# Third batch handed over from raw fp32 to split fp32r halfway through its contraction, with the first pair's work reordered on ACT, DVE and PE, and the adapter-id load changed

A Trainium2 kernel in raw Bass, reviewed for correctness before it was run.

## The reference

~~~python
import numpy as np
import jax
import jax.numpy as jnp
def _softmax(x, axis=-1):
    return jax.nn.softmax(x, axis=axis)
def _gelu(x):
    return jax.nn.gelu(x, approximate=True)
def _silu(x):
    return jax.nn.silu(x)
def _sigmoid(x):
    return jax.nn.sigmoid(x)
def _layernorm(x, axis=-1, eps=1e-05):
    m = jnp.mean(x, axis=axis, keepdims=True)
    v = jnp.var(x, axis=axis, keepdims=True)
    return (x - m) / jnp.sqrt(v + eps)
def _scatter_add(tgt, idx, src, axis=0):
    return tgt.at[idx].add(src)
def _segment_sum(src, seg, n):
    return jax.ops.segment_sum(src, seg, n)
kernel_name = 'mk_adaln_ffn_d1_seqx_r8_a91e5d'
def setup_inputs(seed: int=0):
    np.random.seed(seed)
    _w = jnp.asarray
    def _rec_inputs():
        import jax
        import jax.numpy as jnp
        _rk = jax.random.key(seed)
        x = -7.109e-05 + 0.9999 * jax.random.normal(jax.random.fold_in(_rk, 1), (8, 128, 512), jnp.float32)
        _lenS = 128 - jax.random.randint(jax.random.fold_in(_rk, 7), (8,), 0, max(1, 128 // 4) + 1, jnp.int32)
        _lenS2 = 128 - jax.random.randint(jax.random.fold_in(_rk, 8), (8,), 0, max(1, 128 // 4) + 1, jnp.int32)
        itok_B_1_14 = jax.random.randint(jax.random.fold_in(_rk, 11), (8,), 1, 15, jnp.int32)
        return (x, itok_B_1_14)
    x, itok_B_1_14 = _rec_inputs()
    def _L0_cond_setup():
        import jax, jax.numpy as jnp
        import numpy as np
        B, S, D_IN = (8, 256, 512)
        A, D_OUT = (16, 512)
        key = jax.random.key(seed)
        k1, k2, k3 = jax.random.split(key, 3)
        x = jax.random.normal(k1, (B, S, D_IN), dtype=jnp.float32)
        weight = jax.random.normal(k2, (A, D_OUT, D_IN), dtype=jnp.float32) * 0.02
        adapter_ids = jax.random.randint(k3, (B,), 0, A, dtype=jnp.int64)
        return {'x': x, 'weight': weight, 'adapter_ids': adapter_ids}
    _L0_cond_all = _L0_cond_setup()
    _L0_cond_in = {k: v for k, v in _L0_cond_all.items() if k in ('weight',)}
    del _L0_cond_all
    def _L0_ffn_setup():
        import jax, jax.numpy as jnp
        import numpy as np
        IMAGE_START_POS = 34
        Q_START = IMAGE_START_POS + 72 + 1
        Q_END = -1
        LORA_ALPHA = 32
        LORA_RANK = 16
        SCALING = LORA_ALPHA / LORA_RANK
        key = jax.random.key(seed)
        ks = jax.random.split(key, 7)
        B_, S, D, O, E, R = (4, 256, 512, 512, 8, LORA_RANK)
        s = 0.02
        return {'x': jax.random.normal(ks[0], (B_, S, D), jnp.float32), 'W': jax.random.normal(ks[1], (O, D), jnp.float32) * s, 'b': jax.random.normal(ks[2], (O,), jnp.float32) * s, 'A': jax.random.normal(ks[3], (E, R, D), jnp.float32) * s, 'B': jax.random.normal(ks[4], (E, O, R), jnp.float32) * s, 'router_W': jax.random.normal(ks[5], (E, D), jnp.float32) * s, 'router_b': jax.random.normal(ks[6], (E,), jnp.float32) * s}
    _L0_ffn_all = _L0_ffn_setup()
    _L0_ffn_in = {k: v for k, v in _L0_ffn_all.items() if k in ('W', 'b', 'A', 'B', 'router_W', 'router_b')}
    del _L0_ffn_all
    return {'x': x, 'itok_B_1_14': itok_B_1_14, 'L0_cond_weight': _L0_cond_in['weight'], 'L0_ffn_W': _L0_ffn_in['W'], 'L0_ffn_b': _L0_ffn_in['b'], 'L0_ffn_A': _L0_ffn_in['A'], 'L0_ffn_B': _L0_ffn_in['B'], 'L0_ffn_router_W': _L0_ffn_in['router_W'], 'L0_ffn_router_b': _L0_ffn_in['router_b']}
def reference(x, itok_B_1_14, L0_cond_weight, L0_ffn_W, L0_ffn_b, L0_ffn_A, L0_ffn_B, L0_ffn_router_W, L0_ffn_router_b):
    import jax
    import jax.numpy as jnp
    def _L0_cond_ref(x, weight, adapter_ids):
        import jax, jax.numpy as jnp
        import numpy as np
        B, S, D_IN = (8, 256, 512)
        A, D_OUT = (16, 512)
        w = weight[adapter_ids]
        return jnp.einsum('bij,bkj->bik', x, w)
    def _L0_ffn_ref(x, W, b, A, B, router_W, router_b):
        import jax, jax.numpy as jnp
        import numpy as np
        IMAGE_START_POS = 34
        Q_START = IMAGE_START_POS + 72 + 1
        Q_END = -1
        LORA_ALPHA = 32
        LORA_RANK = 16
        SCALING = LORA_ALPHA / LORA_RANK
        x_q = x[:, Q_START:Q_END, :]
        q = x_q.mean(axis=1)
        logits = q @ router_W.T + router_b
        routing = jax.nn.softmax(logits, axis=-1)
        base = x @ W.T + b
        t = jnp.einsum('bsd,erd->bser', x, A)
        lora = jnp.einsum('bser,eor,be->bso', t, B, routing) * SCALING
        return base + lora
    x = x + _L0_ffn_ref(_L0_cond_ref(x, L0_cond_weight, itok_B_1_14), L0_ffn_W, L0_ffn_b, L0_ffn_A, L0_ffn_B, L0_ffn_router_W, L0_ffn_router_b)
    return x
_drawn_inputs = setup_inputs
def setup_inputs(seed=0):
    import zlib
    import numpy as np
    out = dict(_drawn_inputs(seed))
    spreads = {}
    factors = {'L0_ffn_b': 2.909,
     'L0_ffn_A': 4.662,
     'L0_ffn_B': 4.658,
     'L0_ffn_router_W': 8.0,
     'L0_ffn_router_b': 8.0}
    for name, (base, spread) in spreads.items():
        noise = np.random.default_rng([zlib.crc32(name.encode()), seed]).standard_normal(out[name].shape)
        drawn = base * np.exp(spread * noise) if base else spread * noise
        out[name] = jnp.asarray(drawn.astype(out[name].dtype))
    for name, factor in factors.items():
        out[name] = (out[name] * factor).astype(out[name].dtype)
    return out
~~~

## The kernel before

This version passed the check below.

~~~python
from contextlib import ExitStack
import concourse.bass as bass
from concourse import mybir
P = 128
F32 = mybir.dt.float32
F32R = mybir.dt.float32r
BF16 = mybir.dt.bfloat16
ALU = mybir.AluOpType
ACT = mybir.ActivationFunctionType
AX = mybir.AxisListType
Q_START, Q_END = 107, 127
LORA_SCALE = 2.0
CONSTS = 44
def adapter_lora_kernel(nc, xT, ids, wcT, azT, bT, consts, out):
    B, _, C, S = xT.shape
    D = C * P
    NADAPT = wcT.shape[0]
    E = (CONSTS - C) // (C + 1)
    R = P // E
    PAIRS = B // 2
    N2 = 2 * S
    RAW = 3
    WARM_UPS = 9
    assert S == P and C == 4 and B == 8
    with ExitStack() as ctx:
        def sb(name, shape, dt=F32):
            return ctx.enter_context(nc.sbuf_tensor(name, shape, dt))
        def psum(name):
            return ctx.enter_context(nc.psum_tensor(name, [P, D], F32))
        def sem(name):
            return ctx.enter_context(nc.semaphore(name))
        xT_raw = sb("xT_raw", [P, B, C, S])
        wc_raw = sb("wc_raw", [P, B, C, D])
        az_raw = sb("az_raw", [P, C + 1, C, P])
        b_raw = sb("b_raw", [P, D])
        const = sb("const", [P, CONSTS])
        xT_hi = [sb(f"xT_hi{n}", [P, C, S], F32R) for n in range(2)]
        xT_lo = [sb(f"xT_lo{n}", [P, C, S], F32R) for n in range(2)]
        wc_hi = [sb(f"wc_hi{n}", [P, C, D], F32R) for n in range(2)]
        wc_lo = [sb(f"wc_lo{n}", [P, C, D], F32R) for n in range(2)]
        az_hi = sb("az_hi", [P, C + 1, C, P], F32R)
        az_lo = sb("az_lo", [P, C + 1, C, P], F32R)
        b_hi = sb("b_hi", [P, D], F32R)
        b_lo = sb("b_lo", [P, D], F32R)
        ident = sb("ident", [P, P])
        ones = sb("ones", [P, P])
        mask = sb("mask", [P, E])
        warm = sb("warm", [P, D], BF16)
        junk = sb("junk", [P, 1])
        y_sb = sb("y_sb", [P, D])
        yT_hi = [sb(f"yT_hi{n}", [P, C, 2, S], F32R) for n in range(2)]
        yT_lo = [sb(f"yT_lo{n}", [P, C, 2, S], F32R) for n in range(2)]
        q = sb("q", [P, 2, C])
        prod = sb("prod", [P, 2, C, E])
        part = sb("part", [P, 2, E])
        logit = sb("logit", [P, 2, E])
        nmax = sb("nmax", [P, 2])
        expd = sb("expd", [P, 2, E])
        esum = sb("esum", [P, 2])
        rsum = sb("rsum", [P, 2])
        picked = sb("picked", [P, 2, E])
        rout = sb("rout", [P, 2])
        tsT_hi = sb("tsT_hi", [P, 2, S], F32R)
        tsT_lo = sb("tsT_lo", [P, 2, S], F32R)
        o_sb = sb("o_sb", [P, PAIRS, C, 2, S])
        ps_y = psum("ps_y")
        ps_yT = psum("ps_yT")
        ps_t = psum("ps_t")
        ps_l = psum("ps_l")
        ps_o = [psum(f"ps_o{c}") for c in range(C)]
        rw = const[:, 0:C * E]
        rbias = const[:, C * E:C * E + E]
        bias = const[:, C * E + E:CONSTS]
        x_in = [sem(f"x{b}_in") for b in range(B)]
        CHUNKS = [C if b < RAW else 2 for b in range(B)]
        wc_in = [[sem(f"wc{b}_in{n}") for n in range(CHUNKS[b])] for b in range(B)]
        az_in = [sem(f"az{n}_in") for n in range(C + 1)]
        b_in = sem("b_in")
        const_in = sem("const_in")
        stored = [sem(f"stored{g}") for g in range(PAIRS - 1)]
        last_stored = [sem(f"last_stored{c}") for c in range(C)]
        warm_ready = sem("warm_ready")
        ident_zeroed = sem("ident_zeroed")
        ident_ready = sem("ident_ready")
        mask_set = sem("mask_set")
        mask_ready = sem("mask_ready")
        ones_ready = sem("ones_ready")
        az_hi_ready = sem("az_hi_ready")
        az_lo_ready = sem("az_lo_ready")
        b_hi_ready = sem("b_hi_ready")
        b_lo_ready = sem("b_lo_ready")
        xT_hi_ready = sem("xT_hi_ready")
        xT_lo_ready = sem("xT_lo_ready")
        wc_hi_ready = sem("wc_hi_ready")
        wc_lo_ready = sem("wc_lo_ready")
        y_done = sem("y_done")
        y_copied = sem("y_copied")
        yT_done = sem("yT_done")
        yT_hi_ready = sem("yT_hi_ready")
        yT_lo_ready = sem("yT_lo_ready")
        q_ready = sem("q_ready")
        prod_ready = sem("prod_ready")
        part_ready = sem("part_ready")
        logit_done = sem("logit_done")
        logit_ready = sem("logit_ready")
        nmax_ready = sem("nmax_ready")
        exp_ready = sem("exp_ready")
        rsum_ready = sem("rsum_ready")
        rout_ready = sem("rout_ready")
        t_done = sem("t_done")
        tsT_hi_ready = sem("tsT_hi_ready")
        tsT_lo_ready = sem("tsT_lo_ready")
        o_done = [sem(f"o_done{c}") for c in range(C)]
        o_ready = [sem(f"o_ready{c}") for c in range(C)]
        HALF = C // 2
        def flat(t):
            return t.rearrange("p c s -> p (c s)")
        def per_chunk(t):
            return t.rearrange("p (c s) -> p c s", c=C)
        def chunks_of(b, n):
            per = C // CHUNKS[b]
            return slice(per * n, per * (n + 1))
        def halves_split(b, h):
            return 2 * (b - RAW) + h + 1
        block = ctx.enter_context(nc.Block())
        @block.sync
        def _(sp):
            _, a = nc.values_load_multi_w_load_instructions(ids, engines=[mybir.EngineType.SP], min_val=0,
                                                            max_val=NADAPT - 1)
            def load_wc(b):
                for n in range(CHUNKS[b]):
                    sp.dma_start(wc_raw[:, b, chunks_of(b, n), :].rearrange("p c o -> p (c o)"),
                                 wcT[bass.ds(a[b], 1), :, chunks_of(b, n), :].rearrange("a p c o -> (a p) (c o)"))\
                        .then_inc(wc_in[b][n], 16)
            def load_x(b):
                sp.dma_start(xT_raw[:, b], xT[b]).then_inc(x_in[b], 16)
            load_wc(0)
            load_wc(1)
            load_x(2)
            load_wc(2)
            for n in range(2, C + 1):
                sp.dma_start(az_raw[:, n], azT[n]).then_inc(az_in[n], 16)
            sp.dma_start(b_raw[:], bT).then_inc(b_in, 16)
            for b in range(RAW, B):
                load_x(b)
                load_wc(b)
            for g in range(PAIRS - 1):
                for c in range(C):
                    sp.wait_ge(o_ready[c], g + 1)
                sp.dma_start(out[g], o_sb[:, g].rearrange("p c b s -> p c (b s)")).then_inc(stored[g], 16)
            for c in range(C):
                sp.wait_ge(o_ready[c], PAIRS)
                sp.dma_start(out[PAIRS - 1, :, c], o_sb[:, PAIRS - 1, c].rearrange("p b s -> p (b s)"))\
                    .then_inc(last_stored[c], 16)
            for g in range(PAIRS - 1):
                sp.wait_ge(stored[g], 16)
            for c in range(C):
                sp.wait_ge(last_stored[c], 16)
        @block.gpsimd
        def _(pool):
            nc.gpsimd.memset(ident[:], 0.0).then_inc(ident_zeroed, 1)
            nc.gpsimd.memset(mask[:], LORA_SCALE).then_inc(mask_set, 1)
            nc.gpsimd.memset(ones[:], 1.0).then_inc(ones_ready, 1)
            pool.wait_ge(ident_zeroed, 1)
            nc.gpsimd.affine_select(out=ident[:], in_=ident[:], compare_op=ALU.not_equal, fill=1.0, base=0,
                                    pattern=[[-1, P]], channel_multiplier=1).then_inc(ident_ready, 1)
            pool.wait_ge(mask_set, 1)
            nc.gpsimd.affine_select(out=mask[:], in_=mask[:], compare_op=ALU.is_ge, fill=0.0, base=0,
                                    pattern=[[-R, E]], channel_multiplier=1).then_inc(mask_set, 1)
            pool.wait_ge(mask_set, 2)
            nc.gpsimd.affine_select(out=mask[:], in_=mask[:], compare_op=ALU.is_ge, fill=0.0, base=R - 1,
                                    pattern=[[R, E]], channel_multiplier=-1).then_inc(mask_ready, 1)
        @block.scalar
        def _(act):
            copy = nc.scalar.copy
            def hi_az(n):
                act.wait_ge(az_in[n], 16)
                copy(flat(az_hi[:, n]), flat(az_raw[:, n])).then_inc(az_hi_ready, 1)
            def hi_b():
                act.wait_ge(b_in, 16)
                copy(b_hi[:], b_raw[:]).then_inc(b_hi_ready, 1)
            def copy_y(b, bank):
                act.wait_ge(y_done, b + 1)
                copy(y_sb[:], bank[:]).then_inc(y_copied, 1)
            def hi_yT(b):
                act.wait_ge(yT_done, b + 1)
                copy(yT_hi[b // 2 % 2][:, :, b % 2, :], per_chunk(ps_yT[:])).then_inc(yT_hi_ready, 1)
            def hi_x(b):
                act.wait_ge(x_in[b], 16)
                copy(flat(xT_hi[b % 2][:]), flat(xT_raw[:, b])).then_inc(xT_hi_ready, 1)
            def hi_wc(b):
                for h in range(2):
                    act.wait_ge(wc_in[b][h], 16)
                    copy(flat(wc_hi[b % 2][:, chunks_of(b, h), :]), flat(wc_raw[:, b, chunks_of(b, h), :]))\
                        .then_inc(wc_hi_ready, 1)
            def exponent(g):
                act.wait_ge(nmax_ready, g + 1)
                for i in range(2):
                    nc.scalar.activation(expd[:, i, :], logit[:, i, :], ACT.Exp, bias=nmax[:, i:i + 1], scale=1.0,
                                         accum_out=esum[:, i:i + 1]).then_inc(exp_ready, 1)
            def hi_tsT(g):
                act.wait_ge(rout_ready, 2 * g + 2)
                act.wait_ge(t_done, g + 1)
                for i in range(2):
                    nc.scalar.activation(tsT_hi[:, i, :], ps_t[:, i * S:(i + 1) * S], ACT.Copy,
                                         scale=rout[:, i:i + 1]).then_inc(tsT_hi_ready, 1)
            act.dma_start(xT_raw[:, 0], xT[0]).then_inc(x_in[0], 16)
            for n in range(2):
                act.dma_start(az_raw[:, n], azT[n]).then_inc(az_in[n], 16)
            act.dma_start(const[:], consts).then_inc(const_in, 16)
            act.dma_start(xT_raw[:, 1], xT[1]).then_inc(x_in[1], 16)
            act.wait_ge(warm_ready, 1)
            nc.scalar.activation(junk[:], warm[:, 0:1], ACT.Exp)
            hi_az(0)
            hi_az(1)
            copy_y(0, ps_y)
            hi_yT(0)
            copy_y(1, ps_o[3])
            hi_yT(1)
            copy_y(2, ps_y)
            hi_az(2)
            exponent(0)
            hi_az(3)
            hi_b()
            hi_yT(2)
            hi_tsT(0)
            hi_az(4)
            for b in (3, 4):
                hi_x(b)
                hi_wc(b)
            copy_y(3, ps_y)
            hi_yT(3)
            hi_x(5)
            hi_wc(5)
            for g in range(1, PAIRS - 1):
                exponent(g)
                copy_y(2 * g + 2, ps_y)
                hi_tsT(g)
                hi_yT(2 * g + 2)
                if 2 * g + 4 < B:
                    hi_x(2 * g + 4)
                    hi_wc(2 * g + 4)
                copy_y(2 * g + 3, ps_y)
                hi_yT(2 * g + 3)
                if 2 * g + 5 < B:
                    hi_x(2 * g + 5)
                    hi_wc(2 * g + 5)
            exponent(PAIRS - 1)
            hi_tsT(PAIRS - 1)
        @block.vector
        def _(dve):
            tt = nc.vector.tensor_tensor
            stt = nc.vector.scalar_tensor_tensor
            def lo_az(n):
                dve.wait_ge(az_hi_ready, n + 1)
                tt(flat(az_lo[:, n]), flat(az_raw[:, n]), flat(az_hi[:, n]).bitcast(F32), ALU.subtract)\
                    .then_inc(az_lo_ready, 1)
            def lo_b():
                dve.wait_ge(b_hi_ready, 1)
                tt(b_lo[:], b_raw[:], b_hi[:].bitcast(F32), ALU.subtract).then_inc(b_lo_ready, 1)
            def lo_x(b):
                dve.wait_ge(xT_hi_ready, b - RAW + 1)
                tt(flat(xT_lo[b % 2][:]), flat(xT_raw[:, b]), flat(xT_hi[b % 2][:]).bitcast(F32), ALU.subtract)\
                    .then_inc(xT_lo_ready, 1)
            def lo_wc(b):
                for h in range(2):
                    part_h = chunks_of(b, h)
                    dve.wait_ge(wc_hi_ready, halves_split(b, h))
                    tt(flat(wc_lo[b % 2][:, part_h, :]), flat(wc_raw[:, b, part_h, :]),
                       flat(wc_hi[b % 2][:, part_h, :]).bitcast(F32), ALU.subtract).then_inc(wc_lo_ready, 1)
            def lo_yT(b):
                pair, i = b // 2 % 2, b % 2
                dve.wait_ge(yT_hi_ready, b + 1)
                tt(yT_lo[pair][:, :, i, :], per_chunk(ps_yT[:]), yT_hi[pair][:, :, i, :].bitcast(F32),
                   ALU.subtract).then_inc(yT_lo_ready, 1)
                nc.vector.tensor_reduce(q[:, i, :], per_chunk(ps_yT[:])[:, :, Q_START:Q_END], AX.X, ALU.add)\
                    .then_inc(q_ready, 1)
            def router_parts(g):
                dve.wait_ge(q_ready, 2 * g + 2)
                tt(prod[:].rearrange("p b c e -> p (b c) e"),
                   q[:].rearrange("p b c -> p (b c)").unsqueeze(2).to_broadcast([P, 2 * C, E]),
                   rw.unsqueeze(1).to_broadcast([P, 2, C * E]).rearrange("p b (c e) -> p b c e", c=C), ALU.mult)\
                    .then_inc(prod_ready, 1)
                dve.wait_ge(prod_ready, g + 1)
                nc.vector.tensor_reduce(part[:], prod[:].rearrange("p b c e -> p b e c"), AX.X, ALU.add)\
                    .then_inc(part_ready, 1)
            def logits(g):
                dve.wait_ge(logit_done, g + 1)
                stt(out=logit[:], in0=ps_l[:, 0:2 * E].rearrange("p (b e) -> p b e", b=2),
                    scalar=1.0 / (Q_END - Q_START), in1=rbias.unsqueeze(1).to_broadcast([P, 2, E]), op0=ALU.mult,
                    op1=ALU.add).then_inc(logit_ready, 1)
                dve.wait_ge(logit_ready, g + 1)
                nc.vector.tensor_reduce(nmax[:], logit[:], AX.X, ALU.max, negate=True).then_inc(nmax_ready, 1)
            def routing(g):
                dve.wait_ge(exp_ready, 2 * g + 2)
                nc.vector.reciprocal(rsum[:], esum[:]).then_inc(rsum_ready, 1)
                dve.wait_ge(rsum_ready, g + 1)
                for i in range(2):
                    stt(out=picked[:, i, :], in0=expd[:, i, :], scalar=rsum[:, i:i + 1], in1=mask[:], op0=ALU.mult,
                        op1=ALU.mult, accum_out=rout[:, i:i + 1]).then_inc(rout_ready, 1)
            def lo_tsT(g):
                dve.wait_ge(tsT_hi_ready, 2 * g + 2)
                for i in range(2):
                    stt(out=tsT_lo[:, i, :], in0=ps_t[:, i * S:(i + 1) * S], scalar=rout[:, i:i + 1],
                        in1=tsT_hi[:, i, :].bitcast(F32), op0=ALU.mult, op1=ALU.subtract).then_inc(tsT_lo_ready, 1)
            def finish(g, c):
                dve.wait_ge(o_done[c], g + 1)
                stt(out=o_sb[:, g, c], in0=ps_o[c][:, 0:N2].rearrange("p (b s) -> p b s", b=2),
                    scalar=bias[:, c:c + 1], in1=xT_raw[:, 2 * g:2 * g + 2, c, :], op0=ALU.add, op1=ALU.add)\
                    .then_inc(o_ready[c], 1)
            nc.vector.memset(warm[:], 0.0).then_inc(warm_ready, 1)
            lo_az(0)
            lo_az(1)
            lo_yT(0)
            lo_yT(1)
            dve.wait_ge(const_in, 16)
            router_parts(0)
            lo_az(2)
            logits(0)
            lo_az(3)
            dve.wait_ge(mask_ready, 1)
            routing(0)
            lo_b()
            lo_yT(2)
            lo_tsT(0)
            lo_az(4)
            lo_x(3)
            lo_wc(3)
            dve.wait_ge(x_in[0], 16)
            dve.wait_ge(x_in[1], 16)
            for c in range(3):
                finish(0, c)
            lo_x(4)
            lo_wc(4)
            lo_yT(3)
            for g in range(1, PAIRS):
                router_parts(g)
                finish(g - 1, 3)
                if 2 * g + 3 < B:
                    lo_wc(2 * g + 3)
                logits(g)
                if 2 * g + 3 < B:
                    lo_x(2 * g + 3)
                routing(g)
                lo_tsT(g)
                if 2 * g + 2 < B:
                    lo_yT(2 * g + 2)
                if g == 1:
                    dve.wait_ge(x_in[2], 16)
                finish(g, 0)
                finish(g, 1)
                if 2 * g + 4 < B:
                    lo_x(2 * g + 4)
                    lo_wc(2 * g + 4)
                finish(g, 2)
                if 2 * g + 3 < B:
                    lo_yT(2 * g + 3)
            finish(PAIRS - 1, 3)
        @block.tensor
        def _(pe):
            mm = nc.tensor.matmul
            def y_raw(b, c, bank):
                pe.wait_ge(wc_in[b][c], 16)
                last = mm(bank[:], xT_raw[:, b, c, :], wc_raw[:, b, c, :], start=(c == 0), stop=(c == C - 1))
                if c == C - 1:
                    last.then_inc(y_done, 1)
            def y_split(b, c):
                i = b % 2
                if c == 0:
                    pe.wait_ge(xT_lo_ready, b - RAW + 1)
                if c % HALF == 0:
                    pe.wait_ge(wc_lo_ready, halves_split(b, c // HALF))
                mm(ps_y[:], xT_hi[i][:, c, :], wc_hi[i][:, c, :], start=(c == 0), stop=False)
                mm(ps_y[:], xT_hi[i][:, c, :], wc_lo[i][:, c, :], start=False, stop=False)
                last = mm(ps_y[:], xT_lo[i][:, c, :], wc_hi[i][:, c, :], start=False, stop=(c == C - 1))
                if c == C - 1:
                    last.then_inc(y_done, 1)
            def transpose_y(b):
                pe.wait_ge(y_copied, b + 1)
                if b > 0:
                    pe.wait_ge(q_ready, b)
                for c in range(C):
                    last = nc.tensor.transpose(ps_yT[:, c * S:(c + 1) * S], y_sb[:, c * P:(c + 1) * P], ident[:])
                last.then_inc(yT_done, 1)
            def products(g, n, bank, stop):
                pair = g % 2
                for c in range(C):
                    for k, (stat, mov) in enumerate(((az_hi, yT_hi), (az_lo, yT_hi), (az_hi, yT_lo))):
                        last = mm(bank[:, 0:N2], stat[:, n, c, :], mov[pair][:, c].rearrange("p b s -> p (b s)"),
                                  start=(c == 0 and k == 0), stop=(stop and c == C - 1 and k == 2))
                return last
            def project_t(g):
                pe.wait_ge(yT_lo_ready, 2 * g + 2)
                products(g, 0, ps_t, True).then_inc(t_done, 1)
            def base(g, c):
                if g > 0:
                    pe.wait_ge(o_ready[c], g)
                products(g, c + 1, ps_o[c], False)
            def lora(g, c):
                pe.wait_ge(tsT_lo_ready, 2 * g + 2)
                cols = slice(c * P, (c + 1) * P)
                for k, (stat, mov) in enumerate(((b_hi, tsT_hi), (b_lo, tsT_hi), (b_hi, tsT_lo))):
                    last = mm(ps_o[c][:, 0:N2], stat[:, cols], mov[:].rearrange("p b s -> p (b s)"), start=False,
                              stop=(k == 2))
                last.then_inc(o_done[c], 1)
            def logits(g):
                pe.wait_ge(part_ready, g + 1)
                mm(ps_l[:, 0:2 * E], ones[:], part[:].rearrange("p b e -> p (b e)"), start=True, stop=True)\
                    .then_inc(logit_done, 1)
            pe.wait_ge(warm_ready, 1)
            for _ in range(WARM_UPS):
                mm(ps_l[:], warm[:, 0:P], warm[:], start=True, stop=True)
            pe.wait_ge(x_in[0], 16)
            for c in range(C):
                y_raw(0, c, ps_y)
            pe.wait_ge(x_in[1], 16)
            for c in range(C):
                y_raw(1, c, ps_o[3])
                if c == 1:
                    pe.wait_ge(ident_ready, 1)
                    transpose_y(0)
            pe.wait_ge(x_in[2], 16)
            for c in range(C):
                y_raw(2, c, ps_y)
                if c == 1:
                    transpose_y(1)
            pe.wait_ge(az_lo_ready, 1)
            project_t(0)
            pe.wait_ge(ones_ready, 1)
            logits(0)
            pe.wait_ge(az_lo_ready, 2)
            base(0, 0)
            transpose_y(2)
            pe.wait_ge(az_lo_ready, 3)
            base(0, 1)
            pe.wait_ge(az_lo_ready, 4)
            base(0, 2)
            pe.wait_ge(b_lo_ready, 1)
            for c in range(3):
                lora(0, c)
            for c in range(C):
                y_split(3, c)
            pe.wait_ge(az_lo_ready, 5)
            base(0, 3)
            transpose_y(3)
            lora(0, 3)
            for g in range(1, PAIRS - 1):
                y_split(2 * g + 2, 0)
                y_split(2 * g + 2, 1)
                project_t(g)
                logits(g)
                y_split(2 * g + 2, 2)
                y_split(2 * g + 2, 3)
                base(g, 0)
                transpose_y(2 * g + 2)
                base(g, 1)
                lora(g, 0)
                lora(g, 1)
                for c in range(C):
                    y_split(2 * g + 3, c)
                base(g, 2)
                transpose_y(2 * g + 3)
                lora(g, 2)
                base(g, 3)
                lora(g, 3)
            g = PAIRS - 1
            project_t(g)
            logits(g)
            for c in range(3):
                base(g, c)
            for c in range(3):
                lora(g, c)
            base(g, 3)
            lora(g, 3)
def kernel(x, itok_B_1_14, L0_cond_weight, L0_ffn_W, L0_ffn_b, L0_ffn_A, L0_ffn_B, L0_ffn_router_W,
           L0_ffn_router_b):
    import numpy as np
    import concourse.bacc as bacc
    from concourse.bass_utils import run_bass_kernel_spmd
    x, wc, w, bias, a, b, rw, rb = (np.asarray(v) for v in (
        x, L0_cond_weight, L0_ffn_W, L0_ffn_b, L0_ffn_A, L0_ffn_B, L0_ffn_router_W, L0_ffn_router_b))
    nb, s, d = x.shape
    c = d // P
    e, r, _ = a.shape
    def contraction_first(m):
        m = np.moveaxis(m.reshape(*m.shape[:-1], c, P), (-1, -2), (-3, -2))
        return np.ascontiguousarray(m)
    az = np.concatenate([a.reshape(e * r, d), w]).reshape(c + 1, P, d)
    consts = np.concatenate([contraction_first(rw).reshape(P, c * e), np.broadcast_to(rb.reshape(1, e), (P, e)),
                             bias.reshape(c, P).T], axis=1)
    arrays = {
        "xT": contraction_first(x),
        "ids": np.ascontiguousarray(np.asarray(itok_B_1_14).reshape(1, nb)),
        "wcT": contraction_first(wc),
        "azT": contraction_first(az),
        "bT": np.ascontiguousarray(b.transpose(0, 2, 1).reshape(e * r, d)),
        "consts": np.ascontiguousarray(consts),
    }
    nc = bacc.Bacc("TRN2", target_bir_lowering=False, num_devices=1)
    args = [nc.dram_tensor(f"in_{n}_dram", v.shape, mybir.dt.from_np(v.dtype), kind="ExternalInput").ap()
            for n, v in arrays.items()]
    out = nc.dram_tensor("out_0_dram", (nb // 2, P, c, 2 * s), F32, kind="ExternalOutput").ap()
    adapter_lora_kernel(nc, *args, out)
    got = run_bass_kernel_spmd(nc, [{f"in_{n}_dram": v for n, v in arrays.items()}], core_ids=[0])
    outT = got.results[0]["out_0_dram"].reshape(nb // 2, P, c, 2, s)
    return np.ascontiguousarray(outT.transpose(0, 3, 4, 2, 1).reshape(nb, s, d))
~~~

## The change

The change shortens the opening of the kernel. Batch 2 now runs its first two contraction chunks as raw fp32 matmuls while data is still arriving. Its last two chunks run as the cheaper hi/lo fp32r products, accumulated in the same PSUM bank. The ACT, DVE and PE streams for the first pair are reordered so that the router, the LoRA products and the first finishes start earlier, with more warm-up matmuls in front. The adapter-id load drops its runtime bounds check, on the ground that each adapter DMA checks its own address.

~~~diff
--- before.py
+++ after.py
@@ -18,10 +18,10 @@
     E = (CONSTS - C) // (C + 1)
     R = P // E
     PAIRS = B // 2
     N2 = 2 * S
-    RAW = 3
-    WARM_UPS = 9
+    RAW = 2
+    WARM_UPS = 15
     assert S == P and C == 4 and B == 8
     with ExitStack() as ctx:
         def sb(name, shape, dt=F32):
             return ctx.enter_context(nc.sbuf_tensor(name, shape, dt))
@@ -71,9 +71,9 @@
         rw = const[:, 0:C * E]
         rbias = const[:, C * E:C * E + E]
         bias = const[:, C * E + E:CONSTS]
         x_in = [sem(f"x{b}_in") for b in range(B)]
-        CHUNKS = [C if b < RAW else 2 for b in range(B)]
+        CHUNKS = [C if b <= RAW else 2 for b in range(B)]
         wc_in = [[sem(f"wc{b}_in{n}") for n in range(CHUNKS[b])] for b in range(B)]
         az_in = [sem(f"az{n}_in") for n in range(C + 1)]
         b_in = sem("b_in")
         const_in = sem("const_in")
@@ -119,15 +119,22 @@
             return t.rearrange("p (c s) -> p c s", c=C)
         def chunks_of(b, n):
             per = C // CHUNKS[b]
             return slice(per * n, per * (n + 1))
+        def half_of(h):
+            return slice(HALF * h, HALF * (h + 1))
+        def split_chunks(b):
+            return slice(HALF if b == RAW else 0, C)
+        def split_halves(b):
+            return range(1 if b == RAW else 0, 2)
         def halves_split(b, h):
-            return 2 * (b - RAW) + h + 1
+            return 2 * (b - RAW) + h
         block = ctx.enter_context(nc.Block())
         @block.sync
         def _(sp):
-            _, a = nc.values_load_multi_w_load_instructions(ids, engines=[mybir.EngineType.SP], min_val=0,
-                                                            max_val=NADAPT - 1)
+            _, a = nc.values_load_multi_w_load_instructions(
+                ids, engines=[mybir.EngineType.SP], min_val=0, max_val=NADAPT - 1,
+                skip_runtime_bounds_check_because="each load of an adapter checks its own address against the table")
             def load_wc(b):
                 for n in range(CHUNKS[b]):
                     sp.dma_start(wc_raw[:, b, chunks_of(b, n), :].rearrange("p c o -> p (c o)"),
                                  wcT[bass.ds(a[b], 1), :, chunks_of(b, n), :].rearrange("a p c o -> (a p) (c o)"))\
@@ -140,9 +147,9 @@
             load_wc(2)
             for n in range(2, C + 1):
                 sp.dma_start(az_raw[:, n], azT[n]).then_inc(az_in[n], 16)
             sp.dma_start(b_raw[:], bT).then_inc(b_in, 16)
-            for b in range(RAW, B):
+            for b in range(RAW + 1, B):
                 load_x(b)
                 load_wc(b)
             for g in range(PAIRS - 1):
                 for c in range(C):
@@ -186,13 +193,16 @@
                 act.wait_ge(yT_done, b + 1)
                 copy(yT_hi[b // 2 % 2][:, :, b % 2, :], per_chunk(ps_yT[:])).then_inc(yT_hi_ready, 1)
             def hi_x(b):
                 act.wait_ge(x_in[b], 16)
-                copy(flat(xT_hi[b % 2][:]), flat(xT_raw[:, b])).then_inc(xT_hi_ready, 1)
+                copy(flat(xT_hi[b % 2][:, split_chunks(b)]), flat(xT_raw[:, b, split_chunks(b)]))\
+                    .then_inc(xT_hi_ready, 1)
             def hi_wc(b):
-                for h in range(2):
-                    act.wait_ge(wc_in[b][h], 16)
-                    copy(flat(wc_hi[b % 2][:, chunks_of(b, h), :]), flat(wc_raw[:, b, chunks_of(b, h), :]))\
+                for h in split_halves(b):
+                    per = CHUNKS[b] // 2
+                    for n in range(per * h, per * (h + 1)):
+                        act.wait_ge(wc_in[b][n], 16)
+                    copy(flat(wc_hi[b % 2][:, half_of(h), :]), flat(wc_raw[:, b, half_of(h), :]))\
                         .then_inc(wc_hi_ready, 1)
             def exponent(g):
                 act.wait_ge(nmax_ready, g + 1)
                 for i in range(2):
@@ -216,19 +226,22 @@
             copy_y(0, ps_y)
             hi_yT(0)
             copy_y(1, ps_o[3])
             hi_yT(1)
-            copy_y(2, ps_y)
+            hi_x(2)
+            hi_wc(2)
             hi_az(2)
             exponent(0)
+            hi_b()
+            copy_y(2, ps_y)
+            hi_tsT(0)
+            hi_yT(2)
             hi_az(3)
-            hi_b()
-            hi_yT(2)
-            hi_tsT(0)
+            hi_x(3)
+            hi_wc(3)
             hi_az(4)
-            for b in (3, 4):
-                hi_x(b)
-                hi_wc(b)
+            hi_x(4)
+            hi_wc(4)
             copy_y(3, ps_y)
             hi_yT(3)
             hi_x(5)
             hi_wc(5)
@@ -259,13 +272,14 @@
                 dve.wait_ge(b_hi_ready, 1)
                 tt(b_lo[:], b_raw[:], b_hi[:].bitcast(F32), ALU.subtract).then_inc(b_lo_ready, 1)
             def lo_x(b):
                 dve.wait_ge(xT_hi_ready, b - RAW + 1)
-                tt(flat(xT_lo[b % 2][:]), flat(xT_raw[:, b]), flat(xT_hi[b % 2][:]).bitcast(F32), ALU.subtract)\
-                    .then_inc(xT_lo_ready, 1)
+                own = split_chunks(b)
+                tt(flat(xT_lo[b % 2][:, own]), flat(xT_raw[:, b, own]), flat(xT_hi[b % 2][:, own]).bitcast(F32),
+                   ALU.subtract).then_inc(xT_lo_ready, 1)
             def lo_wc(b):
-                for h in range(2):
-                    part_h = chunks_of(b, h)
+                for h in split_halves(b):
+                    part_h = half_of(h)
                     dve.wait_ge(wc_hi_ready, halves_split(b, h))
                     tt(flat(wc_lo[b % 2][:, part_h, :]), flat(wc_raw[:, b, part_h, :]),
                        flat(wc_hi[b % 2][:, part_h, :]).bitcast(F32), ALU.subtract).then_inc(wc_lo_ready, 1)
             def lo_yT(b):
@@ -314,23 +328,26 @@
             lo_yT(0)
             lo_yT(1)
             dve.wait_ge(const_in, 16)
             router_parts(0)
+            lo_x(2)
+            lo_wc(2)
+            logits(0)
             lo_az(2)
-            logits(0)
-            lo_az(3)
             dve.wait_ge(mask_ready, 1)
             routing(0)
             lo_b()
+            lo_tsT(0)
             lo_yT(2)
-            lo_tsT(0)
-            lo_az(4)
+            lo_az(3)
+            dve.wait_ge(x_in[0], 16)
+            dve.wait_ge(x_in[1], 16)
+            finish(0, 0)
+            finish(0, 1)
             lo_x(3)
             lo_wc(3)
-            dve.wait_ge(x_in[0], 16)
-            dve.wait_ge(x_in[1], 16)
-            for c in range(3):
-                finish(0, c)
+            lo_az(4)
+            finish(0, 2)
             lo_x(4)
             lo_wc(4)
             lo_yT(3)
             for g in range(1, PAIRS):
@@ -365,9 +382,9 @@
                 if c == C - 1:
                     last.then_inc(y_done, 1)
             def y_split(b, c):
                 i = b % 2
-                if c == 0:
+                if c == split_chunks(b).start:
                     pe.wait_ge(xT_lo_ready, b - RAW + 1)
                 if c % HALF == 0:
                     pe.wait_ge(wc_lo_ready, halves_split(b, c // HALF))
                 mm(ps_y[:], xT_hi[i][:, c, :], wc_hi[i][:, c, :], start=(c == 0), stop=False)
@@ -419,26 +436,28 @@
                 if c == 1:
                     pe.wait_ge(ident_ready, 1)
                     transpose_y(0)
             pe.wait_ge(x_in[2], 16)
-            for c in range(C):
-                y_raw(2, c, ps_y)
-                if c == 1:
-                    transpose_y(1)
+            y_raw(2, 0, ps_y)
+            transpose_y(1)
+            y_raw(2, 1, ps_y)
             pe.wait_ge(az_lo_ready, 1)
             project_t(0)
             pe.wait_ge(ones_ready, 1)
             logits(0)
+            y_split(2, 2)
+            y_split(2, 3)
             pe.wait_ge(az_lo_ready, 2)
             base(0, 0)
             transpose_y(2)
             pe.wait_ge(az_lo_ready, 3)
             base(0, 1)
+            pe.wait_ge(b_lo_ready, 1)
+            lora(0, 0)
+            lora(0, 1)
             pe.wait_ge(az_lo_ready, 4)
             base(0, 2)
-            pe.wait_ge(b_lo_ready, 1)
-            for c in range(3):
-                lora(0, c)
+            lora(0, 2)
             for c in range(C):
                 y_split(3, c)
             pe.wait_ge(az_lo_ready, 5)
             base(0, 3)
~~~

## The check

The check is the build for the chip, then a run in the instruction-level simulator with its race detector on. The run must end, and the outputs must be finite and agree with the reference within bounds. The ways it can end:

A. it passes
B. a data race: two accesses to the same memory (SBUF, PSUM or DRAM) that nothing orders, a PSUM bank conflict among them
C. a semaphore race: a wait that different increments can meet, or an increment or clear that is not ordered with a wait and can change what the wait sees
D. deadlock or hang: instructions wait on each other for ever, whether the build finds the cycle, the simulator stops, or the run times out
E. NaN or inf turns up in an output or on the way
F. wrong values: finite, but they differ from the reference by more than the check allows
G. a read of memory that was never written or still holds another tile's data, or an access out of bounds
H. the build refuses the kernel: no space, an operand or instruction that the hardware rules do not allow, or a check of the builder such as low-precision accumulation
I. the chip stops the program with an error

## The review, before the run

**Mixed accumulation in `ps_y`.** `y_raw(2, 0, ps_y)` has `start=True`. `y_raw(2, 1)` and the six fp32r matmuls of `y_split(2, 2)` and `y_split(2, 3)` all have `start=False`, because `start=(c == 0)`. `y_done` is raised once, at `c == C - 1`, so it reaches 3 as `copy_y(2, ps_y)` expects. The transposes, `project_t(0)` and `logits(0)` issued between use `ps_yT`, `ps_t` and `ps_l`. The eight tensors are 2 KiB each, one bank apiece. A starting matmul clears written-bits only in its own bank (the Trainium skill, "PSUM — Partial Sum Buffer"), so the open group survives. fp32 and fp32r operands both add into fp32 PSUM.

**Semaphore counts.**
- `halves_split` is now `2 * (b - RAW) + h`. Batch 2 has only h=1, giving 1; batch 3 gives 2 and 3; batch 4 gives 4 and 5.
- `split_halves` makes ACT and DVE increment `wc_hi_ready` and `wc_lo_ready` in exactly that sequence.
- `xT_hi_ready` and `xT_lo_ready` reach 1 for batch 2 and 2 for batch 3, matching `b - RAW + 1`.
- `y_split(2, 2)` takes its x wait because `split_chunks(2).start` is 2.
- `hi_wc(2)` has `per` = 2, so it waits for `wc_in[2][2]` and `wc_in[2][3]`. From batch 3 on `per` is 1.
- `CHUNKS` still evaluates to 4,4,4,2,2,2,2,2, so the loads and semaphores are the same set. `range(RAW + 1, B)` does not load batch 2 twice.

**Reuse of slot 0.** Batch 2 now occupies chunks 2–3 of `xT_hi[0]`, `xT_lo[0]`, `wc_hi[0]` and `wc_lo[0]`, which batch 4 overwrites.
- ACT runs `copy_y(2, ps_y)`, which waits `y_done` ≥ 3, before `hi_x(4)`. PE's reads are therefore over.
- PE had waited for `xT_lo_ready` and `wc_lo_ready`, so DVE's reads are over too.
- DVE's `lo_x(4)` and `lo_wc(4)` follow ACT's increments, so they inherit the same ordering.
- Chunks 0–1 of slot 0 stay unwritten until batch 4, and nothing reads them earlier.

**Other reused buffers.**
- `y_sb`: `copy_y(2)` follows `hi_yT(1)` (`yT_done` ≥ 2), and `copy_y(3)` follows `hi_yT(2)`.
- `ps_y`: batch 3 starts after `transpose_y(2)` has waited `y_copied` ≥ 3.
- `ps_yT`: each transpose after the first waits `q_ready`, which follows both the ACT and the DVE reads.
- `ps_o[3]`: `base(0, 3)` comes after `transpose_y(1)` waited `y_copied` ≥ 2.
- `ps_t`, `tsT_hi`, `tsT_lo`: `hi_tsT(1)` needs `t_done` ≥ 2, and `project_t(1)` is issued after `lora(0, 3)`.
- `expd`, `esum`: `exponent(1)` follows `hi_tsT(0)`, which waited `rout_ready` ≥ 2.
- `q`: `lo_yT(2)` follows the `prod_ready` wait.

**Deadlock.** PE reaches `logits(0)` with only `router_parts(0)` needed. DVE's `lo_x(2)` and `lo_wc(2)` need ACT's `hi_x(2)` and `hi_wc(2)`, which stand before `exponent(0)`. ACT's `copy_y(2)` needs `y_split(2, 3)`, which needs only those DVE steps. `hi_tsT(0)` needs `routing(0)`, which precedes `lo_tsT(0)`. `hi_yT(2)` needs `transpose_y(2)`, which needs `az_lo_ready` ≥ 2 and `copy_y(2)`. `lora(0, 0)` needs `lo_b` and `lo_tsT(0)`, both ahead of `finish(0, 0)` on DVE. `base(0, 2)` needs `lo_az(3)`, also ahead. `base(0, 3)` needs `lo_az(4)`, which depends on ACT steps before `copy_y(3)`. No cycle appears, and the steady loop is unchanged.

**Operand and data ordering.** The az order stays 0 to 4 on both ACT and DVE, so the PE thresholds 2 to 5 still name the right blocks. The `x_in[0]` and `x_in[1]` waits still precede `finish(0, 0)`, and `const_in` precedes all uses. The sliced `flat` views are contiguous with matching shapes. Fifteen warm-ups write `ps_l` before its `start=True` use.

**Numerics.** Batch 2 gains the hi/lo error already accepted for batches 3–7. Ids lie in 1–14 against 16 adapters, so the skipped check cannot matter for these inputs.

**Least trust.** The keyword `skip_runtime_bounds_check_because` cannot be confirmed from the code shown. A signature without it would fail the build. The mixed fp32/fp32r group comes second.

A 0.88, B 0.03, C 0.01, D 0.02, E 0.005, F 0.015, G 0.01, H 0.025, I 0.005.

Forecast: A

## The result

The version passed the check.

## An earlier try

An earlier version of this change failed with a data race:

~~~text
RaceCondition: Single-core race (core 0)
WRITE(xT_raw) without proper synchronization with prior op WRITE(xT_raw) that updates x2_in to 16, but this WRITE only waited on x2_in >= 0. Both are SDMA packets (numbered per (queue, engine) ring, over the whole run, in the order their producers registered them): prior is packets on HWDGE queue of SP (qSPDynamicHW) engines 0,1,2,3,4,5,6,7,8,9,10,11,12,13,14,15 (#8 on engine 0); current is packets on HWDGE queue of SP (qSPDynamicHW) engines 0,1,2,3,4,5,6,7,8,9,10,11,12,13,14,15 (#17 on engine 0): same ring (engine 0), but no packet from #8 up to (not including) #17 carries DMB or WB, and a bi [cut]
Prior Instruction I-111 :  SP DMACopy out=[dt.float32@xT_raw_set+1024:[[4096, 128], [1, 512]]] in=[dt.float32@in_xT_dram_set+131072:[[512, 128], [1, 512]]] queue=qSPDynamicHW mode=Copy oob_is_err=True cce_op=AluOpType.bypass single_packet=False ant_dge_precooked=True  update:S[x2_in]+=16
[cut]
~~~

From that version to this one:

~~~diff
--- before.py
+++ after.py
@@ -148,7 +148,7 @@
             for n in range(2, C + 1):
                 sp.dma_start(az_raw[:, n], azT[n]).then_inc(az_in[n], 16)
             sp.dma_start(b_raw[:], bT).then_inc(b_in, 16)
-            for b in range(RAW, B):
+            for b in range(RAW + 1, B):
                 load_x(b)
                 load_wc(b)
             for g in range(PAIRS - 1):
~~~

## Which parts matter

Each of these was run through the same check:

- the change without its part at lines 144 to 230 (from `for b in range(RAW, B):`) of the kernel before: failed with a data race ("RaceCondition: Single-core race (core 0) / WRITE(xT_raw) without proper synchronization with prior op WRITE(xT_raw) that updates x2_in to 16, but this WRITE only waited on x2_in >= 0. Both are SDMA packets (numbered per (queue, engine) ring, over the whole run, in the order their producers registered them): prior is packets on HWDGE queue of SP (qSPDynamicHW) engines 0,1,2,3,4,5,6,7,8,9,10,11,12,13,14,15 (#8 on engine 0); current is packets on HWDGE queue of SP (qSPDynamicHW) engines 0,1,2,3,4,5,6,7,8,9,10,11,12,13,14,15 (#17 on engine 0): same ring (eng")
- the change without its part at lines 263 to 320 (from `tt(flat(xT_lo[b % 2][:]), flat(xT_raw[:, b]), flat(xT_hi[b % 2][:]).bi`) of the kernel before: deadlocked ("DeadlockException: Deadlock detected! / simulate(): machine quiescent with 7 timeline(s) still parked — deadlock: /   core 0 I-1043: parked on SemWait { wait: SyncWait { sync_type: semaphore, id: 96, ant_name: Some("barrier_Pool_Activation_PE_DVE_SP_gather"), wait_mode: sem_ge_imm, wait_value: Some(4), wait_reg: None }, receive_overhead_ns: 8 }")
- the change without its part at lines 324 to 369 (from `lo_yT(2)`) of the kernel before: read memory that it had not written, or went out of bounds ("RuntimeError: Attempt to read data for sbuf tensor az_lo (id: 20) accessed memory that's uninitialized")

## Why

**Batch 2 is loaded once.** `load_x(2)` and `load_wc(2)` stand by name near the top of the SP stream. With `RAW = 2`, the old `for b in range(RAW, B):` would start at batch 2 and load it again. The new line is `for b in range(RAW + 1, B):`.

The earlier try differed from this version only in that line, and it failed with a race of one write on `xT_raw` against another. The prior write starts at element 1024. One batch of `xT_raw` is C·S = 512 elements per partition, so that is batch 2. The second load "only waited on x2_in >= 0", and sharing a ring did not help. The run without lines 144 to 230, which restores the old loop, failed with the same race.

**The DVE stream produces batch 2's low parts early.** `lo_x(2)` and `lo_wc(2)` stand after `router_parts(0)`. Without lines 263 to 320 those calls vanish and `lo_az(3)` stays right after `logits(0)`. The run deadlocked. The printed text names only a barrier wait, so the cycle is read from the code:
- On PE, `y_split(2, 2)` comes before `y_split(2, 3)`. It waits for `xT_lo_ready` ≥ 1.
- On DVE, `lo_az(3)` then comes before the first `lo_x`, which is `lo_x(3)`. It waits for `az_hi_ready` ≥ 4.
- On ACT, `copy_y(2, ps_y)` comes before `hi_az(3)`. It waits for `y_done` ≥ 3, which `y_split(2, 3)` raises.

So PE waits for DVE, DVE for ACT and ACT for PE. In the shipped order `lo_az(3)` comes later and `lo_x(2)` earlier.

**The order of the `lo_az` calls gives the counts their meaning.** `az_lo_ready` is a bare count, and PE takes 4 to mean that block 3 is written. Without lines 324 to 369, the removal of the early `lo_az(3)` remains but its new place after `lo_yT(2)` is lost. By the code, `lo_az(4)` then supplies the fourth increment. PE passes `pe.wait_ge(az_lo_ready, 4)`, and `base(0, 2)` reads `az_lo[:, 3]`, which nobody wrote. The run reported uninitialised memory in `az_lo`.

**Counts for the half batch.** `halves_split` lost its `+ 1` because batch 2 gives one half only: batch 2 is count 1, batch 3 is 2 and 3, batch 4 is 4 and 5. With the old `+ 1`, `lo_wc(2)` would wait for 2. The next `wc_hi_ready` increment comes from `hi_wc(3)`, which stands after `copy_y(2, ps_y)` on ACT, so the streams would hang (not run).

**One accumulation group of two kinds.** Only `y_raw(2, 0, ps_y)` has `start=True`; `start=(c == 0)` is false for chunks 1 to 3. The work issued between goes to `ps_yT`, `ps_t` and `ps_l`. The Trainium skill, "PSUM — Partial Sum Buffer", says a starting matmul clears bits only in its own bank, and each of these tensors fills one bank. A start at chunk 2 would have dropped the first two chunks (not run).

**Reuse of slot 0.** Batch 4 overwrites what batch 2 put in `xT_hi[0]` and its companions. `hi_x(4)` follows `copy_y(2, ps_y)`, so PE has finished reading. Moving it ahead would remove that ordering (not run).

**Not settled.** No run isolates the change of `halves_split` alone, the mixed group or the slot reuse. The pass shows that they hold together for these inputs. The pass does settle that the builder accepts `skip_runtime_bounds_check_because`, but with ids in 1 to 14 and 16 adapters it never tests an id out of range. No timing is shown, so any gain in speed is open.

## On a chip

The pass leaves open how a chip sums raw fp32 and fp32r matmuls in one accumulation group. The PSUM page states the accumulate rule for matmuls without `start` but shows no such mixed group. Behaviour on an adapter id outside the table, with the runtime check skipped, is also open; nothing shown tests it.

## The review in hindsight

The review was right, and three of its steps bear on faults that the runs show. It noted that "`range(RAW + 1, B)` does not load batch 2 twice", which is exactly the fault of the earlier try. It counted `halves_split` out as 1, then 2 and 3, then 4 and 5, which no run isolates. In its deadlock paragraph it saw that `copy_y(2)` needs `y_split(2, 3)`, "which needs only those DVE steps"; the deadlocked run took those steps away.

It also checked that "The az order stays 0 to 4 on both ACT and DVE", the property whose loss gave the uninitialised read of `az_lo`.

A small flaw is one of weighting. It named the keyword argument as the place of least trust, while two of the places that the runs show to be fragile, the load loop and the order of the `lo_az` calls, got a sentence or two each. The doubt about the keyword was fair, since the code shown does not contain the builder's signature.

## What to carry to other kernels

When a constant that splits a range changes, look at every loop and call that uses it: an item loaded by name must not fall into the range as well. A second DMA into the same bytes can race with the first even on the same queue, so check that its issue is ordered after the full count of the first one's semaphore. Where a counting semaphore stands for "block n is ready", moving a producer can change what the count means, so list the producers, and check that their order is kept and that each still appears exactly once. For reordered streams on several engines, find the wait in front of each moved call and follow it until it ends in something already done.
